# A change to a kernel

A Trainium2 kernel in raw Bass. Each change is traced through the code before it is run; then its result is given, and at the end why.

## The inputs

From the reference program:

~~~python
kernel_name = 'mk_gnn_resnorm_d2_gnn_r64_40e1db'
~~~

The reference program's inputs, by name, type and shape:

~~~text
x: float32 [100000, 32]
src: int32 [25000]
dst: int32 [25000]
edge_attr_3: float32 [25000, 3]
edge_weight: float32 [25000]
edge_weight1: float32 [25000, 1]
L0_gnn_W1: float32 [96, 32]
L0_gnn_b1: float32 [32]
L0_gnn_W2: float32 [32, 32]
L0_gnn_b2: float32 [32]
L0_gnn_W3: float32 [32, 32]
L0_gnn_b3: float32 [32]
L0_gnn_W4: float32 [32, 32]
L0_gnn_b4: float32 [32]
L1_gnn_w1: float32 [1, 64]
L1_gnn_b1: float32 [64]
L1_gnn_w2: float32 [64, 384]
L1_gnn_b2: float32 [384]
~~~

## The kernel

This version passes the check below. Parts that the changes do not touch are left out, as marked.

~~~python
from contextlib import ExitStack
from math import sqrt
import concourse.bass as bass
from concourse import mybir
F32 = mybir.dt.float32
I32 = mybir.dt.int32
ALU = mybir.AluOpType
ACT = mybir.ActivationFunctionType
AX_X = mybir.AxisListType.X
P = 128
N, E, D = 100000, 25000, 32
J = 4
WIN = P * J
NW = -(-N // WIN)
NPAD = NW * WIN
NT = -(-E // P)
U = 7
NG = NT // U
HALF = NT // 2
BW = 4
NB = NW // BW
BC = BW * P
PAD_NODE = N + P
EPS = 1e-5
HID, RC = 64, 384
# ... lines 26 to 32 left out
def count(g, per, off=0):
    i, k = g
    return i * (2 * per) + (k * per + off)
def slot_count(g, per):
    i, k = g
    return i * per + (k // 2 + 1) * per
def wait(eng, sem, value):
    if isinstance(value, int) and value <= 0:
        return
    eng.wait_ge(sem, value)
def over_pairs(eng, step, n):
    step((0, 0))
    step((0, 1))
    with eng.Fori(0, n // 2 - 1) as i:
        step((i, 2))
        step((i, 3))
    if n % 2:
        step((n // 2 - 1, 2))
def staged(eng, stages, n):
    lag = len(stages)
    def step(s, ends=False):
        for k in reversed(range(lag)):
            if stages[k] and (not ends or 0 <= s[1] - k < n):
                stages[k]((s[0], s[1] - k))
    peeled = lag + 1 + (lag + 1) % 2
    pairs = (n - peeled) // 2
    for s in range(peeled):
        step((0, s), ends=True)
    with eng.Fori(0, pairs) as i:
        step((i, peeled))
        step((i, peeled + 1))
    for s in range(peeled + 2 * pairs, n + lag - 1):
        step((0, s), ends=True)
def act_copy(act, out, in_):
    return act.activation(out, in_, ACT.Copy)
def wait_here(pool, sem, value, passed):
    if isinstance(value, int):
        return wait(pool, sem, value)
    pool.wait_ge(sem, value)
    pool.sem_inc(passed, 1)
class Chain:
    def __init__(self, eng, sem, per):
        self.eng, self.sem, self.per = eng, sem, per
    def begin(self, g):
        self.g, self.n = g, 0
    def mark(self, instruction):
        instruction.then_inc(self.sem, 1)
        self.n += 1
    def need(self, back=0):
        wait(self.eng, self.sem, count(self.g, self.per, self.n - back))
    def end(self):
        assert self.n == self.per, (self.n, self.per)
def gnn_kernel(nc, x, src, dst, ea, ew, ew1, W1, b1, W2, b2, W3, b3, W4, b4, rw1, rb1, rw2, rb2, out):
    x_w = x.rearrange("(w p j) f -> p w (j f)", p=P, j=J)
    out_w = out.rearrange("(w p j) f -> p w (j f)", p=P, j=J)
    def dram(name):
        return nc.dram_tensor(name, (NPAD, D), F32, kind="Internal").ap()
    def windows(a):
        return a.rearrange("(w p j) f -> p w (j f)", p=P, j=J)
    acc_in, acc_out, xc_d, x1_d = dram("acc_in"), dram("acc_out"), dram("xc_d"), dram("x1_d")
    acc_l1 = [dram("acc_l1a"), dram("acc_l1b")]
    with ExitStack() as ctx:
        def sb(name, shape, dt=F32):
            return ctx.enter_context(nc.sbuf_tensor(name, shape, dt))
        phase_1, phase_2 = ExitStack(), ExitStack()
        def sb1(name, shape, dt=F32):
            return phase_1.enter_context(nc.sbuf_tensor(name, shape, dt))
        def sb2(name, shape, dt=F32):
            return phase_2.enter_context(nc.sbuf_tensor(name, shape, dt))
        def sem(name):
            return ctx.enter_context(nc.semaphore(name))
        def pair(make, name, *a):
            return [make(f"{name}{h}", *a) for h in range(2)]
        res = sb("res", [P, NW, P])
        ident = sb("ident", [P, P])
        lower = sb("lower", [P, P])
        zeros = sb("zeros", [P, 512])
        neg_half = sb("neg_half", [P, BW * J])
        tr_i = sb("tr_i", [P, 1], I32)
        tr_f = sb("tr_f", [P, 1])
        key_f = sb("key_f", [P, 2, NT])
        key_i = sb("key_i", [P, 2, NT + U], I32)
        to_spare = sb("to_spare", [P, 2, NT])
        w1e = sb("w1e", [P, NT])
# ... lines 117 to 152 left out
        xcen = pair(sb1, "xcen", [P, U, P])
        phase_1.close()
        ld_a = pair(sb, "ld_a", [P, BC])
        ld_b = pair(sb, "ld_b", [P, BC])
        ld_c = pair(sb, "ld_c", [P, BC])
        pre = pair(sb, "pre", [P, BC])
        yc = pair(sb, "yc", [P, BC])
        ysq = pair(sb, "ysq", [P, BC])
        ssq = sb("ssq", [P, BW * J])
        rstd = sb("rstd", [P, BW * J])
        rz = pair(sb, "rz", [P, BW * J])
        vz = pair(sb, "vz", [P, BW * J])
        dz = pair(sb, "dz", [P, BW * J])
        hid = [pair(sb2, f"hid{n}_", [P, BC]) for n in range(4)]
        phase_2.close()
        arow = pair(sb, "arow", [HID, U * P])
        ht = pair(sb, "ht", [HID + 1, U * P])
        feat5 = sb("feat5", [P, U, 8, 5])
        fd = pair(sb, "fd", [P, U, 2, 8])
# ... lines 172 to 181 left out
        psum = [ctx.enter_context(nc.psum_tensor(f"bank{n}", [P, 512], F32)) for n in range(8)]
        def two_banks(n):
            return lambda k: psum[n + k // 4][:, (k % 4) * P:(k % 4 + 1) * P]
        s_const = sem("s_const")
        s_fill = sem("s_fill")
        s_wld = sem("s_wld")
        s_eld = sem("s_eld")
        s_zero = sem("s_zero")
        s_zero1 = sem("s_zero1")
        s_erow = sem("s_erow")
        s_ecol = sem("s_ecol")
        s_prep = sem("s_prep")
        s_passed = sem("s_passed")
# ... lines 195 to 222 left out
        m_pre = sem("m_pre")
        m_mm = [sem(f"m_mm{n}") for n in range(5)]
        m_act = [sem(f"m_act{n}") for n in range(4)]
        m_y = sem("m_y")
        m_sq = sem("m_sq")
        m_ssq = sem("m_ssq")
        m_var = sem("m_var")
        m_rs = sem("m_rs")
        m_x1 = sem("m_x1")
        m_st = sem("m_st")
        c_rows = pair(sem, "c_rows")
        c_arow = pair(sem, "c_arow")
        c_ones = sem("c_ones")
        c_gidx = sem("c_gidx")
# ... lines 237 to 251 left out
        z_n = sem("z_n")
        z_sum = sem("z_sum")
        z_dve = sem("z_dve")
        z_y = sem("z_y")
        z_sq = sem("z_sq")
        z_var = sem("z_var")
        z_root = sem("z_root")
        z_r = sem("z_r")
        z_out = sem("z_out")
        z_st = pair(sem, "z_st")
        def landed_3(g, c, more=0):
            i, k = g
            in_pair = [(h + t) % 2 for h in range(k % 2 + 1) for t in range(U)].count(c)
            return i * (16 * U) + 16 * ((k // 2) * U + in_pair + more)
        N_WLD = 16 * (8 * J + 5)
        @block.sync
        def _(sp):
            half = lambda a: a.rearrange("(c r) q -> r c q", c=2)
            sp.dma_start(idx_rows[:, 0], half(src)).then_inc(s_eld, 16)
            sp.dma_start(idx_rows[:, 1], half(dst)).then_inc(s_eld, 16)
            sp.dma_start(val_rows[:, 2], half(ew1)).then_inc(s_eld, 16)
            sp.dma_start(ea_rows[:, :, :], half(ea)).then_inc(s_eld, 16)
            sp.wait_ge(s_fill, 6)
            def load_1(g):
                h = g[1] % 2
                t0 = count(g, U)
                wait(sp, a_same, count(g, 2, -2))
                for rows, a in ((rows_s[h], src), (rows_d[h], dst)):
                    sp.dma_start(rows[:, :, :], a[bass.ds(t0, U), :].partition_broadcast(P)).then_inc(a_rows[h], 16)
                wait(sp, a_xt_p, count(g, 1, -1))
                wait(sp, a_xcen, count(g, 1, -1))
                sp.dma_start(xw[h][:, :, :], x_w[:, bass.ds(t0, U), :]).then_inc(a_xw[h], 16)
            load_1((0, 0))
            for n, wt in enumerate((W1[2 * D:3 * D, :], W2, W3, W4)):
                for j in range(J):
                    s = slice(D * j, D * j + D)
                    sp.dma_start((w1c, *wl)[n][s, s], wt).then_inc(s_wld, 16)
            for n, b in enumerate((b1, b2, b3, b4)):
                for j in range(J):
# ... lines 291 to 296 left out
            def store_1(g):
                h = g[1] % 2
                sp.wait_ge(a_xcen, count(g, 1, 1))
                sp.dma_start(windows(xc_d)[:, bass.ds(count(g, U), U), :], xcen[h][:, :, :]).then_inc(a_xst[h], 16)
            def step_1(g):
                load_1((g[0], g[1] + 1))
                store_1(g)
            step_1((0, 0))
            with sp.Fori(0, NG // 2 - 1) as i:
                step_1((i, 1))
                step_1((i, 2))
            store_1((0, NG - 1))
            for h in range(2):
                sp.wait_ge(a_xst[h], 16 * NG // 2)
            for s in a_sc:
                sp.wait_ge(s, 16 * NT)
            def load_2(b):
                h = b[1] % 2
                ws = bass.ds(count(b, BW), BW)
                wait(sp, m_pre, count(b, 1, -1))
                for buf, a in ((ld_a[h], acc_in), (ld_b[h], acc_out)):
                    sp.dma_start(buf[:, :].rearrange("p (w c) -> p w c", w=BW), windows(a)[:, ws, :]).then_inc(m_ld[h], 16)
            def load_xc_2(b):
                h = b[1] % 2
                ws = bass.ds(count(b, BW), BW)
                wait(sp, m_y, count(b, 1, -1))
                sp.dma_start(ld_c[h][:, :].rearrange("p (w c) -> p w c", w=BW), windows(xc_d)[:, ws, :]).then_inc(m_xc[h], 16)
            def store_2(b):
                ws = bass.ds(count(b, BW), BW)
                sp.wait_ge(m_x1, count(b, 1, 1))
                sp.dma_start(windows(x1_d)[:, ws, :], res[:, ws, :]).then_inc(m_st, 16)
            staged(sp, [load_2, None, None, None, None, load_xc_2] + [None] * 4 + [store_2], NB)
            def load_3(g):
                h = g[1] % 2
                t0 = count(g, U)
                wait(sp, c_same, count(g, 1, -1))
                sp.dma_start(rows_d[h][:, :, :], dst[bass.ds(t0, U), :].partition_broadcast(P)).then_inc(c_rows[h], 16)
                wait(sp, c_ht, count(g, 1, -1))
                sp.dma_start(arow[h][:, :].rearrange("p (t q) -> p t q", t=U),
                             ew[bass.ds(t0, U), :].partition_broadcast(HID)).then_inc(c_arow[h], 16)
            over_pairs(sp, load_3, NG)
            for s in c_sc:
                sp.wait_ge(s, 16 * NT // 2)
            def load_4(b):
                h = b[1] % 2
                wait(sp, z_sum, count(b, 1, -1))
                for buf, a in ((ld_a[h], acc_l1[0]), (ld_b[h], acc_l1[1])):
                    sp.dma_start(buf[:, :].rearrange("p (w c) -> p w c", w=BW),
                                 windows(a)[:, bass.ds(count(b, BW), BW), :]).then_inc(z_ld[h], 16)
            def store_4(b):
                h = b[1] % 2
                sp.wait_ge(z_out, count(b, 1, 1))
                sp.dma_start(out_w[:, bass.ds(count(b, BW), BW), :],
                             ysq[h][:, :].rearrange("p (w c) -> p w c", w=BW)).then_inc(z_st[h], 16)
            staged(sp, [load_4, None, None, None, None, store_4], NB)
            sp.wait_ge(z_st[0], 16 * (NB // 2 + 1))
            sp.wait_ge(z_st[1], 16 * (NB // 2))
        @block.gpsimd
        def _(pool):
            pool.memset(ident[:, :], 0.0).then_inc(s_const, 1)
            pool.memset(lower[:, :], 1.0).then_inc(s_const, 1)
            pool.iota(tr_i[:, :], [[0, 1]], base=N, channel_multiplier=1).then_inc(s_const, 1)
            pool.memset(neg_half[:, :], -0.5).then_inc(s_const, 1)
            pool.wait_ge(s_const, 4)
            pool.affine_select(out=ident[:, :], in_=ident[:, :], compare_op=ALU.not_equal, fill=1.0, base=0,
                               pattern=[[-1, P]], channel_multiplier=1).then_inc(s_const, 1)
            pool.affine_select(out=lower[:, :], in_=lower[:, :], compare_op=ALU.is_gt, fill=0.0, base=0,
                               pattern=[[-1, P]], channel_multiplier=1).then_inc(s_const, 1)
            def gather(h, c, k, table, sem_):
                pool.indirect_dma_start(gat[h][:, c, k, :], None, table,
                                        bass.IndirectOffsetOnAxis(ap=gidx[h][:, c, k:k + 1], axis=0)).then_inc(sem_, 16)
            def scatter_1(g, c, k):
                h = g[1] % 2
                wait_here(pool, a_sc[c], count(g, 16 * U, 16 * k), s_passed)
                pool.indirect_dma_start((acc_in, acc_out)[c], bass.IndirectOffsetOnAxis(ap=sidx[h][:, 1 - c, k:k + 1], axis=0),
                                        pay[h][:, c, k, :], None, compute_op=ALU.add).then_inc(a_sc[c], 16)
            def ready_1(g):
                wait_here(pool, a_pay, count(g, 1, 1), s_passed)
                wait_here(pool, a_sidx, count(g, 1, 1), s_passed)
            def step_1(g, first=False):
                h = g[1] % 2
                before = (g[0], g[1] - 2)
                wait_here(pool, a_idx, count(g, 1, 1), s_passed)
                wait_here(pool, a_wmsg, count(g, 1, -1), s_passed)
                for k in range(U):
                    gather(h, 0, k, x, a_gat[h])
                    if not first:
                        if k == 0:
                            ready_1(before)
                        scatter_1(before, 0, k)
                    gather(h, 1, k, x, a_gat[h])
                    if not first:
                        scatter_1(before, 1, k)
            step_1((0, 0), first=True)
            step_1((0, 1), first=True)
            pool.wait_ge(s_zero, 32)
            step_1((0, 2))
            step_1((0, 3))
# ... lines 395 to 404 left out
            pool.wait_ge(a_xw1, 2 * NG)
            def step_2(b):
                h = b[1] % 2
                pool.wait_ge(m_ld[h], slot_count(b, 32))
                wait(pool, m_mm[0], count(b, 1, -1))
                pool.tensor_tensor(ld_a[h][:, :], ld_a[h][:, :], ld_b[h][:, :], ALU.add).then_inc(m_sum1, 1)
                pool.wait_ge(m_sum1, count(b, 1, 1))
                pool.tensor_tensor(pre[h][:, :].rearrange("p (w c) -> p w c", w=BW), ld_a[h][:, :].rearrange("p (w c) -> p w c", w=BW),
                                   res[:, bass.ds(count(b, BW), BW), :], ALU.add).then_inc(m_pre, 1)
            def root_2(b):
                h = b[1] % 2
                pool.wait_ge(m_var, count(b, 1, 1))
                wait(pool, m_x1, count(b, 1, -1))
                pool.tensor_tensor(rz[h][:, :], vz[h][:, :], neg_half[:, :], ALU.pow).then_inc(m_rs, 1)
            staged(pool, [step_2] + [None] * 7 + [root_2], NB)
            def scatter_3(g, k):
                h = g[1] % 2
                c = (h + k) % 2
                earlier_3 = [(h + a) % 2 for a in range(k)].count(c)
                wait_here(pool, c_sc[c], landed_3((g[0], g[1] - 1), c, earlier_3), s_passed)
                pool.indirect_dma_start(acc_l1[c], bass.IndirectOffsetOnAxis(ap=sidx[h][:, 0, k:k + 1], axis=0),
                                        pay1[h][:, k, :], None, compute_op=ALU.add).then_inc(c_sc[c], 16)
            def step_3(g, first=False):
                h = g[1] % 2
                before = (g[0], g[1] - 2)
                wait_here(pool, c_gidx, count(g, 1, 1), s_passed)
                wait_here(pool, c_fk, count(g, 1, -1), s_passed)
                for k in range(U):
                    gather(h, 0, k, x1_d, c_gat[h])
                    if not first:
                        if k == 0:
                            wait_here(pool, c_pay, count(before, 1, 1), s_passed)
                            wait_here(pool, c_sidx, count(before, 1, 1), s_passed)
                        scatter_3(before, k)
            pool.wait_ge(m_st, 16 * NB)
            pool.wait_ge(s_zero1, 32)
            step_3((0, 0), first=True)
            step_3((0, 1), first=True)
# ... lines 443 to 452 left out
            for s in c_sc:
                pool.wait_ge(s, 16 * NT // 2)
            def add_4(b):
                h = b[1] % 2
                pool.wait_ge(z_ld[h], slot_count(b, 32))
                wait(pool, z_y, count(b, 1, -1))
                pool.tensor_tensor(pre[h][:, :], ld_a[h][:, :], ld_b[h][:, :], ALU.add).then_inc(z_sum, 1)
            def norm_4(b):
                h = b[1] % 2
                pool.wait_ge(z_r, count(b, 1, 1))
                wait(pool, z_st[h], slot_count(b, 16) - 16)
                pool.tensor_tensor(ysq[h][:, :].rearrange("p (n f) -> p n f", f=D), yc[h][:, :].rearrange("p (n f) -> p n f", f=D),
                                   rz[h][:, :].unsqueeze(2).broadcast_to([P, BW * J, D]), ALU.mult).then_inc(z_out, 1)
            staged(pool, [add_4, None, None, norm_4], NB)
        @block.scalar
        def _(act):
            act.wait_ge(s_fill, 1)
            for n, a in enumerate((acc_in, acc_out, *acc_l1)):
                act.dma_start(a.rearrange("(p a c) f -> p a (c f)", p=P, c=16),
                              zeros[:, :].unsqueeze(1).broadcast_to([P, NPAD // P // 16, 512])
                              ).then_inc(s_zero if n < 2 else s_zero1, 16)
            act.wait_ge(s_sum, 1)
            act.activation(rnorm[:, :], rsum[:, :], ACT.Sqrt).then_inc(s_norm, 1)
            act.wait_ge(s_wld, N_WLD)
            def step_1(g):
                h = g[1] % 2
                act.wait_ge(a_xt_p, count(g, 1, 1))
                wait(act, a_xw1_p, count(g, 1))
                act_copy(act, xt[:, 0:4, :], psum[0][:, :]).then_inc(a_xt, 1)
                act_copy(act, xt[:, 4:U, :], psum[1][:, 0:3 * P]).then_inc(a_xt, 1)
                act.wait_ge(a_msg_p, count(g, 1, 1))
                wait(act, a_pay_p, count(g, 1))
                act_copy(act, msg_t[:, 0:4, :], psum[2][0:2 * D, :]).then_inc(a_msg, 1)
                act_copy(act, msg_t[:, 4:U, :], psum[3][0:2 * D, 0:3 * P]).then_inc(a_msg, 1)
                act.wait_ge(a_xw1_p, count(g, 1, 1))
                w0 = count(g, U)
                act_copy(act, res[:, bass.ds(w0, 4), :], psum[4][:, :].rearrange("p (w c) -> p w c", w=4)).then_inc(a_xw1, 1)
                act_copy(act, res[:, bass.ds(w0 + 4, 3), :], psum[5][:, 0:3 * P].rearrange("p (w c) -> p w c", w=3)).then_inc(a_xw1, 1)
                act.wait_ge(a_pay_p, count(g, 1, 1))
                for s in a_sc:
                    wait(act, s, count(g, 16 * U, -16 * U))
                act_copy(act, pay[h][:, 0], psum[6][:, 0:U * D].rearrange("p (t f) -> p t f", t=U))
                act_copy(act, pay[h][:, 1], psum[7][:, 0:U * D].rearrange("p (t f) -> p t f", t=U)).then_inc(a_pay, 1)
            over_pairs(act, step_1, NG)
            def tanh(n, b):
                h = b[1] % 2
                act.wait_ge(m_mm[n], count(b, 1, 1))
                wait(act, m_mm[n + 1], count(b, 1, -1))
                act.activation(hid[n][h][:, :], psum[n][:, :], ACT.Tanh, bias=bias[:, n:n + 1]).then_inc(m_act[n], 1)
            def square_2(b):
                h = b[1] % 2
                act.wait_ge(m_y, count(b, 1, 1))
                wait(act, m_x1, count(b, 1, -1))
                act.activation(ysq[h][:, :], yc[h][:, :], ACT.Square, scale=D ** -0.5).then_inc(m_sq, 1)
            staged(act, [lambda b, n=n: tanh(n, b) for n in range(4)] + [None, square_2], NB)
            def step_3(g):
                h = g[1] % 2
                act.wait_ge(c_arow[h], slot_count(g, 16))
                wait(act, c_r, count(g, U, -U))
                act.activation(ht[h][0:HID, :], arow[h][:, :], ACT.Relu, bias=rw1c[:, 1:2], scale=rw1c[:, 0:1]).then_inc(c_ht, 1)
                act.wait_ge(c_gat[h], slot_count(g, 16 * U))
                wait(act, c_fk, count(g, 1))
                vec = gat[h][:, 0, :, 8:32].rearrange("p t (v i) -> p t v i", i=3)
                act_copy(act, feat5[:, :, :, 0:3], vec)
                act_copy(act, feat5[:, :, :, 3:5], vec[:, :, :, 0:2])
                wait(act, c_use, count(g, U, -U))
                act_copy(act, fd[h][:, :, 0, :], gat[h][:, 0, :, 0:8])
                for i in range(3):
                    last = act_copy(act, fk[h][:, :, i, 0, :], vec[:, :, :, i])
                last.then_inc(c_feat, 1)
            def copy_3(g):
                h = g[1] % 2
                act.wait_ge(c_pay_p, count(g, 1, 1))
                for c in range(2):
                    wait(act, c_sc[c], landed_3((g[0], g[1] - 2), c))
                act_copy(act, pay1[h][:, :, :], psum[7][:, 0:U * D].rearrange("p (t f) -> p t f", t=U)).then_inc(c_pay, 1)
            step_3((0, 0))
            step_3((0, 1))
            copy_3((0, 0))
            with act.Fori(0, NG // 2 - 1) as i:
                step_3((i, 2))
                copy_3((i, 1))
                step_3((i, 3))
                copy_3((i, 2))
            copy_3((0, NG - 1))
            def square_4(b):
                h = b[1] % 2
                act.wait_ge(z_y, count(b, 1, 1))
                wait(act, z_var, count(b, 1, -1))
                act.activation(ld_c[h][:, :], yc[h][:, :], ACT.Square, scale=D ** -0.5).then_inc(z_sq, 1)
            def root_4(b):
                h = b[1] % 2
                act.wait_ge(z_var, count(b, 1, 1))
                wait(act, z_r, count(b, 1, -1))
                act.activation(dz[h][:, :], vz[h][:, :], ACT.Sqrt).then_inc(z_root, 1)
            staged(act, [square_4, root_4], NB)
        @block.tensor
        def _(pe):
            pe.wait_ge(s_const, 6)
            pe.wait_ge(s_erow, 1)
            for n in range(6):
                for c in range(2):
                    col = (n % 2) * NT + c * HALF
                    ins = pe.transpose(psum[n // 2][:, col:col + HALF], val_rows[:, n, c, :], ident[0:HALF, 0:HALF])
            ins.then_inc(s_ecol, 1)
            pe.wait_ge(s_ready, 1)
            pe.wait_ge(s_wld, N_WLD)
            def step_1(g):
                h = g[1] % 2
                pe.wait_ge(a_xw[h], slot_count(g, 16))
                wait(pe, a_xt, count(g, 2))
                for k in range(U):
                    ins = pe.transpose(two_banks(0)(k), xw[h][:, k, :], ident[:, :])
                ins.then_inc(a_xt_p, 1)
                pe.wait_ge(a_xt, count(g, 2, 2))
                wait(pe, a_xw1, count(g, 2))
                for k in range(U):
                    ins = pe.matmul(two_banks(4)(k), xt[:, k, :], w1c[:, :], start=True, stop=True)
                ins.then_inc(a_xw1_p, 1)
                pe.wait_ge(a_same, count(g, 2, 2))
                pe.wait_ge(a_wmsg, count(g, 1, 1))
                wait(pe, a_msg, count(g, 2))
                for k in range(U):
                    for c in range(2):
                        ins = pe.matmul(two_banks(2)(k)[D * c:D * c + D, :], wmsg[:, c, k, :], same[:, 1 - c, k, :],
                                        start=True, stop=True)
                ins.then_inc(a_msg_p, 1)
                pe.wait_ge(a_msg, count(g, 2, 2))
                wait(pe, a_pay, count(g, 1))
                for c in range(2):
                    for k in range(U):
                        ins = pe.matmul(psum[6 + c][:, D * k:D * k + D], msg_t[D * c:D * c + D, k, :],
                                        w1ab[D * c:D * c + D, :], start=True, stop=True)
                ins.then_inc(a_pay_p, 1)
# ... lines 587 to 597 left out
            def layer(n, b):
                h = b[1] % 2
                pe.wait_ge(m_act[n - 1], count(b, 1, 1))
                wait(pe, m_act[n], count(b, 1))
                pe.matmul(psum[n][:, :], wl[n - 1][:, :], hid[n - 1][h][:, :], start=True, stop=True).then_inc(m_mm[n], 1)
            def back(b):
                h = b[1] % 2
                pe.wait_ge(m_act[3], count(b, 1, 1))
                wait(pe, m_y, count(b, 1))
                for w in range(BW):
                    ins = pe.matmul(psum[4][:, P * w:P * w + P], hid[3][h][:, P * w:P * w + P], centre[:, :],
# ... lines 609 to 612 left out
            for s in m_act:
                pe.wait_ge(s, NB)
            pe.wait_ge(m_y, NB)
            pe.wait_ge(c_ones, 2)
            def radial(g, k):
# ... lines 618 to 621 left out
                pe.matmul(psum[k][:, 0:RC], ht[h][:, P * k:P * k + P], rw[:, :, :].rearrange("p a b -> p (a b)"),
                          start=True, stop=True).then_inc(c_r, 1)
            def sum_3(g):
                h = g[1] % 2
# ... lines 626 to 630 left out
                ins.then_inc(c_pay_p, 1)
            def step_3(g, first=False):
                for k in range(U):
                    radial(g, k)
                    if k == 2 and not first:
                        sum_3((g[0], g[1] - 1))
# ... lines 637 to 643 left out
        def _(dve):
            dve.memset(zeros[:, :], 0.0).then_inc(s_fill, 1)
            for t in (w1c, *wl):
                dve.memset(t[:, :], 0.0).then_inc(s_fill, 1)
            dve.memset(centre[:, :], 0.0).then_inc(s_fill, 1)
            dve.memset(key_i[:, :, NT:NT + U], 0).then_inc(s_fill, 1)
            dve.memset(sdst_all[:, NT:NT + U], 0).then_inc(s_fill, 1)
            dve.wait_ge(s_fill, 8)
            for j in range(J):
                s = slice(D * j, D * j + D)
                dve.memset(centre[s, s], -1.0 / D).then_inc(s_fill, 1)
            dve.wait_ge(s_fill, 12)
            dve.wait_ge(s_const, 6)
            dve.tensor_tensor(centred[:, :], centre[:, :], ident[:, :], ALU.add).then_inc(s_fill, 1)
            dve.wait_ge(s_fill, 13)
            dve.tensor_copy(centre[:, :], centred[:, :]).then_inc(s_fill, 1)
            dve.tensor_copy(tr_f[:, :], tr_i[:, :]).then_inc(s_fill, 1)
            dve.wait_ge(s_eld, 64)
            dve.tensor_copy(val_rows[:, 0:2], idx_rows[:, :, :, :])
            e3 = ea_rows[:, :, :].rearrange("r c (q i) -> r c q i", i=3)
# ... lines 664 to 679 left out
            prep.need()
            dve.tensor_reduce(rsum[:, :], relsq[:, :, :], AX_X, ALU.add).then_inc(s_sum, 1)
            dve.wait_ge(s_norm, 1)
            prep.mark(dve.reciprocal(rinv[:, :], rnorm[:, :]))
# ... lines 684 to 693 left out
            def step_1(g):
                h = g[1] % 2
                t0 = count(g, U)
                ts = bass.ds(t0, U)
                ch.begin(g)
                dve.wait_ge(a_rows[h], slot_count(g, 32))
                wait(dve, a_msg_p, count(g, 1))
                for c, rows in enumerate((rows_s[h], rows_d[h])):
                    dve.tensor_tensor(same[:, c], rows[:, :, :], key_f[:, c, ts].unsqueeze(2).broadcast_to([P, U, P]),
                                      ALU.is_equal).then_inc(a_same, 1)
                dve.wait_ge(a_same, count(g, 2, 2))
                for c in range(2):
                    ch.mark(dve.tensor_tensor(earlier[:, c], same[:, c], lower[:, :].unsqueeze(1).broadcast_to([P, U, P]), ALU.mult))
                ch.need()
                ch.mark(dve.tensor_reduce(dups[:, :, :], earlier[:, :, :, :], AX_X, ALU.add))
                ch.need()
                ch.mark(dve.scalar_tensor_tensor(out=spare_step[:, :, :], in0=dups[:, :, :], scalar=1.0,
                                                 in1=to_spare[:, :, ts], op0=ALU.min, op1=ALU.mult))
                ch.need()
                ch.mark(dve.tensor_tensor(row_f[:, :, :], spare_step[:, :, :], key_f[:, :, ts], ALU.add))
                ch.need()
                wait(dve, a_gat[1 - h], slot_count((g[0], g[1] - 1), 32 * U))
                dve.tensor_copy(gidx[1 - h][:, :, :], key_i[:, :, bass.ds(t0 + U, U)]).then_inc(a_idx, 1)
                dve.wait_ge(a_xw[h], slot_count(g, 16))
                xn = xw[h][:, :, :].rearrange("p w (j f) -> p (w j) f", f=D)
                ch.mark(dve.tensor_reduce(xmean[:, :], xn, AX_X, ALU.add))
                ch.need()
                wait(dve, a_xst[h], slot_count(g, 16) - 16)
                dve.scalar_tensor_tensor(out=xcen[h][:, :, :].rearrange("p w (j f) -> p (w j) f", f=D),
                                         in0=xmean[:, :].unsqueeze(2).broadcast_to([P, U * J, D]), scalar=-1.0 / D, in1=xn,
                                         op0=ALU.mult, op1=ALU.add).then_inc(a_xcen, 1)
                dve.wait_ge(a_gat[h], slot_count(g, 32 * U))
                dve.tensor_tensor(wmsg[:, :, :, :], gat[h][:, :, :, :],
                                  w1e[:, ts].unsqueeze(1).unsqueeze(3).broadcast_to([P, 2, U, D]), ALU.mult
                                  ).then_inc(a_wmsg, 1)
                for s in a_sc:
                    wait(dve, s, count(g, 16 * U, -16 * U))
                dve.tensor_copy(sdst_all[:, ts], row_f[:, 1, :])
                dve.tensor_copy(sidx[h][:, :, :], row_f[:, :, :]).then_inc(a_sidx, 1)
                ch.end()
# ... lines 734 to 740 left out
            dve.tensor_scalar(rw[:, 8:16, 8:16], b11[:, :, :, 2], C_11_2, None, ALU.mult)
            dve.tensor_scalar(rw[:, 16:24, 8:16], b11[:, :, :, 1], C_11_1, None, ALU.mult)
            dve.tensor_scalar(rw_t[:, :, :], b11[:, :, :, 2], -C_11_2 / 3.0, None, ALU.mult).then_inc(s_wchain, 1)
            dve.wait_ge(s_wchain, 1)
            dve.scalar_tensor_tensor(out=rw[:, 16:24, 0:8], in0=b11[:, :, :, 0], scalar=C_11_0, in1=rw_t[:, :, :],
                                     op0=ALU.mult, op1=ALU.add).then_inc(s_wprep, 1)
            def nodes(a):
                return a.rearrange("p (n f) -> p n f", f=D)
            def add_2(b):
                h = b[1] % 2
                dve.wait_ge(m_mm[4], count(b, 1, 1))
                dve.wait_ge(m_xc[h], slot_count(b, 16))
                wait(dve, m_x1, count(b, 1, -1))
                dve.tensor_tensor(yc[h][:, :], psum[4][:, :], ld_c[h][:, :], ALU.add).then_inc(m_y, 1)
            def var_2(b):
                h = b[1] % 2
                dve.wait_ge(m_sq, count(b, 1, 1))
                dve.tensor_reduce(ssq[:, :], nodes(ysq[h][:, :]), AX_X, ALU.add).then_inc(m_ssq, 1)
                dve.wait_ge(m_ssq, count(b, 1, 1))
                wait(dve, m_rs, count(b, 1, -1))
                dve.tensor_scalar(vz[h][:, :], ssq[:, :], EPS, None, ALU.add).then_inc(m_var, 1)
            def scale_2(b):
                h = b[1] % 2
                dve.wait_ge(m_rs, count(b, 1, 1))
                dve.tensor_tensor(res[:, bass.ds(count(b, BW), BW), :].rearrange("p w (j f) -> p (w j) f", f=D), nodes(yc[h][:, :]),
                                  rz[h][:, :].unsqueeze(2).broadcast_to([P, BW * J, D]), ALU.mult).then_inc(m_x1, 1)
            staged(dve, [add_2, var_2, scale_2], NB)
            for h in range(2):
                dve.memset(ht[h][HID:HID + 1, :], 1.0).then_inc(c_ones, 1)
            dve.tensor_copy(gidx[0][:, 0, :], key_i[:, 0, 0:U]).then_inc(c_gidx, 1)
            cch = Chain(dve, c_dve, 2)
            def reduce_3(g, k):
                q = k % 2
                dve.wait_ge(c_use, count(g, U, k + 1))
                dve.tensor_reduce(red_s[:, k, :], prod_s[q][:, :, :], AX_X, ALU.add)
                dve.tensor_reduce(red_v[:, k, :, :], prod_v[q][:, :, :, :], AX_X, ALU.add).then_inc(c_red, 1)
            def step_3(g):
                h = g[1] % 2
                t0 = count(g, U)
                ts = bass.ds(t0, U)
                cch.begin(g)
                wait(dve, c_gat[1 - h], slot_count((g[0], g[1] - 1), 16 * U))
                dve.tensor_copy(gidx[1 - h][:, 0, :], key_i[:, 0, bass.ds(t0 + U, U)]).then_inc(c_gidx, 1)
                dve.wait_ge(c_rows[h], slot_count(g, 16))
                wait(dve, c_pay_p, count(g, 1, -1))
                dve.tensor_tensor(same[:, h], rows_d[h][:, :, :], key_f[:, 1, ts].unsqueeze(2).broadcast_to([P, U, P]),
                                  ALU.is_equal).then_inc(c_same, 1)
                dve.wait_ge(c_feat, count(g, 1, 1))
                def along(a):
                    return dir5[:, ts, a:a + 3].unsqueeze(2).broadcast_to([P, U, 8, 3])
                dve.tensor_tensor(dprod[:, :, :, :], feat5[:, :, :, 0:3], along(0), ALU.mult)
                dve.tensor_tensor(kp[:, 0], feat5[:, :, :, 2:5], along(1), ALU.mult)
                cch.mark(dve.tensor_tensor(kp[:, 1], feat5[:, :, :, 1:4], along(2), ALU.mult))
                cch.need()
                dve.tensor_reduce(fd[h][:, :, 1, :], dprod[:, :, :, :], AX_X, ALU.add)
                dve.tensor_tensor(fk[h][:, :, :, 1, :].rearrange("p t i v -> p t v i"), kp[:, 0], kp[:, 1],
                                  ALU.subtract).then_inc(c_fk, 1)
                dve.wait_ge(c_fk, count(g, 1, 1))
                for k in range(U):
                    q = k % 2
                    dve.wait_ge(c_r, count(g, U, k + 1))
                    wait(dve, c_red, count(g, U, max(k - 1, 0)))
                    r_s = psum[k][:, 0:256].rearrange("p (u v) -> p u v", v=16)
                    r_v = psum[k][:, 256:384].rearrange("p (u v) -> p u v", v=16)
                    dve.tensor_tensor(prod_s[q][:, :, :], r_s, fd[h][:, k].rearrange("p a v -> p (a v)").unsqueeze(1).broadcast_to([P, 16, 16]),
                                      ALU.mult)
                    dve.tensor_tensor(prod_v[q][:, :, :, :], r_v.unsqueeze(2).broadcast_to([P, 8, 3, 16]),
                                      fk[h][:, k].rearrange("p i a v -> p i (a v)").unsqueeze(1).broadcast_to([P, 8, 3, 16]),
                                      ALU.mult).then_inc(c_use, 1)
                    if k >= 1:
                        reduce_3(g, k - 1)
                reduce_3(g, U - 1)
                dve.wait_ge(c_red, count(g, U, U))
                cch.mark(dve.tensor_tensor(rq[:, :, :, :], red_s[:, :, 8:16].unsqueeze(3).broadcast_to([P, U, 8, 3]), along(0), ALU.mult))
                cch.need()
                dve.tensor_copy(msg1[h][:, :, 0:8], red_s[:, :, 0:8])
                dve.tensor_tensor(msg1[h][:, :, 8:32].rearrange("p t (u i) -> p t u i", i=3), rq[:, :, :, :], red_v[:, :, :, :],
                                  ALU.add).then_inc(c_msg, 1)
                for c in range(2):
                    wait(dve, c_sc[c], landed_3((g[0], g[1] - 2), c))
                dve.tensor_copy(sidx[h][:, 0, :], sdst_all[:, ts]).then_inc(c_sidx, 1)
                cch.end()
            over_pairs(dve, step_3, NG)
            zch = Chain(dve, z_dve, 2)
            def add_4(b):
                h = b[1] % 2
                r = res[:, bass.ds(count(b, BW), BW), :]
                zch.begin(b)
                dve.wait_ge(z_sum, count(b, 1, 1))
                wait(dve, z_out, count(b, 1, -1))
                wait(dve, z_sq, count(b, 1, -1))
                zch.mark(dve.tensor_tensor(pre[h][:, :].rearrange("p (w c) -> p w c", w=BW),
                                           pre[h][:, :].rearrange("p (w c) -> p w c", w=BW), r, ALU.add))
                zch.need()
                zch.mark(dve.tensor_reduce(ssq[:, :], nodes(pre[h][:, :]), AX_X, ALU.add))
                zch.need()
                dve.scalar_tensor_tensor(out=nodes(yc[h][:, :]), in0=ssq[:, :].unsqueeze(2).broadcast_to([P, BW * J, D]),
                                         scalar=-1.0 / D, in1=nodes(pre[h][:, :]), op0=ALU.mult, op1=ALU.add).then_inc(z_y, 1)
                zch.end()
            def norm_4(b):
                h = b[1] % 2
                dve.wait_ge(z_sq, count(b, 1, 1))
                dve.tensor_reduce(rstd[:, :], nodes(ld_c[h][:, :]), AX_X, ALU.add).then_inc(z_n, 1)
                dve.wait_ge(z_n, count(b, 1, 1))
                dve.tensor_scalar(vz[h][:, :], rstd[:, :], EPS, None, ALU.add).then_inc(z_var, 1)
            def inverse_4(b):
                h = b[1] % 2
                dve.wait_ge(z_root, count(b, 1, 1))
                wait(dve, z_out, count(b, 1, -1))
                dve.reciprocal(rz[h][:, :], dz[h][:, :]).then_inc(z_r, 1)
            staged(dve, [add_4, norm_4, inverse_4], NB)
_INS = ["x", "src", "dst", "edge_attr_3", "edge_weight", "edge_weight1",
        "L0_gnn_W1", "L0_gnn_b1", "L0_gnn_W2", "L0_gnn_b2", "L0_gnn_W3", "L0_gnn_b3", "L0_gnn_W4", "L0_gnn_b4",
        "L1_gnn_w1", "L1_gnn_b1", "L1_gnn_w2", "L1_gnn_b2"]
def kernel(**inputs):
    import numpy as np
    import concourse.bacc as bacc
# ... lines 858 to 874 left out
    for n in _INS:
        v = np.ascontiguousarray(a[n])
        arrays[f"in_{n}"] = v
        args.append(nc.dram_tensor(f"in_{n}", v.shape, mybir.dt.from_np(v.dtype), kind="ExternalInput").ap())
    out = nc.dram_tensor("out", (NPAD, D), F32, kind="ExternalOutput").ap()
# ... lines 880 to 883 left out
~~~

## The check

Each version is built for the chip and then run in the instruction-level simulator with its race detector on. The run must end, and the outputs must be finite and agree with the reference within bounds. A version can fail by a data race, a semaphore race, a deadlock, NaN or inf, wrong values, a read of memory that it has not written, or a refusal by the build. The simulator fills memory that was never written with NaN and refuses most reads of bytes that still belong to an earlier tile. The race detector takes semaphore waits and drains, with what follows from them, as order. Queue order serves between TensorE's matmuls and transposes, except in the row-tile case below; on another engine it does not order a compute instruction's write after an earlier compute instruction's read, whatever the distance. It also counts as data races, when nothing orders them, two engines on one PSUM bank and 32-partition quadrant, reads included; two matmuls from different row tiles of one tiling mode into one bank and quadrant; and two Pool instructions in which different Q7 cores both read or both write the same 16 partitions, the cores being counted from each operand's start partition. A wait on an engine's compute instruction covers its earlier compute instructions. Most reads of SBUF or PSUM bytes last written under another tensor's name are refused, padding included.

## Change 1, to the kernel above

~~~diff
--- before.py
+++ after.py
@@ -107,7 +107,6 @@
         ident = sb("ident", [P, P])
         lower = sb("lower", [P, P])
         zeros = sb("zeros", [P, 512])
-        neg_half = sb("neg_half", [P, BW * J])
         tr_i = sb("tr_i", [P, 1], I32)
         tr_f = sb("tr_f", [P, 1])
         key_f = sb("key_f", [P, 2, NT])
@@ -156,13 +155,14 @@
         ld_b = pair(sb, "ld_b", [P, BC])
         ld_c = pair(sb, "ld_c", [P, BC])
         pre = pair(sb, "pre", [P, BC])
-        yc = pair(sb, "yc", [P, BC])
         ysq = pair(sb, "ysq", [P, BC])
         ssq = sb("ssq", [P, BW * J])
+        vps = sb("vps", [P, BW * J])
         rstd = sb("rstd", [P, BW * J])
-        rz = pair(sb, "rz", [P, BW * J])
-        vz = pair(sb, "vz", [P, BW * J])
-        dz = pair(sb, "dz", [P, BW * J])
+        var = sb("var", [P, NB, BW * J])
+        dev = sb("dev", [P, NB, BW * J])
+        rsd = sb("rsd", [P, NB, BW * J])
+        newton = pair(sb, "newton", [P, BW * J])
         hid = [pair(sb2, f"hid{n}_", [P, BC]) for n in range(4)]
         phase_2.close()
         arow = pair(sb, "arow", [HID, U * P])
@@ -185,6 +185,7 @@
         s_const = sem("s_const")
         s_fill = sem("s_fill")
         s_wld = sem("s_wld")
+        s_first = sem("s_first")
         s_eld = sem("s_eld")
         s_zero = sem("s_zero")
         s_zero1 = sem("s_zero1")
@@ -226,8 +227,7 @@
         m_y = sem("m_y")
         m_sq = sem("m_sq")
         m_ssq = sem("m_ssq")
-        m_var = sem("m_var")
-        m_rs = sem("m_rs")
+        m_dve = sem("m_dve")
         m_x1 = sem("m_x1")
         m_st = sem("m_st")
         c_rows = pair(sem, "c_rows")
@@ -259,6 +259,16 @@
         z_r = sem("z_r")
         z_out = sem("z_out")
         z_st = pair(sem, "z_st")
+        def wins(a):
+            return a.rearrange("p (w c) -> p w c", w=BW)
+        def nodes(a):
+            return a.rearrange("p (n f) -> p n f", f=D)
+        def batch(b):
+            return res[:, bass.ds(count(b, BW), BW), :]
+        def rows(b):
+            return batch(b).rearrange("p w (j f) -> p (w j) f", f=D)
+        def small(a, b):
+            return a[:, bass.ds(count(b, 1), 1), :].rearrange("p o n -> p (o n)")
         def landed_3(g, c, more=0):
             i, k = g
             in_pair = [(h + t) % 2 for h in range(k % 2 + 1) for t in range(U)].count(c)
@@ -281,6 +291,8 @@
                 wait(sp, a_xt_p, count(g, 1, -1))
                 wait(sp, a_xcen, count(g, 1, -1))
                 sp.dma_start(xw[h][:, :, :], x_w[:, bass.ds(t0, U), :]).then_inc(a_xw[h], 16)
+            sp.wait_ge(s_eld, 64)
+            sp.sem_inc(s_first, 1)
             load_1((0, 0))
             for n, wt in enumerate((W1[2 * D:3 * D, :], W2, W3, W4)):
                 for j in range(J):
@@ -306,6 +318,9 @@
                 step_1((i, 1))
                 step_1((i, 2))
             store_1((0, NG - 1))
+            for a in acc_l1:
+                sp.dma_start(a.rearrange("(p a c) f -> p a (c f)", p=P, c=16),
+                             zeros[:, :].unsqueeze(1).broadcast_to([P, NPAD // P // 16, 512])).then_inc(s_zero1, 16)
             for h in range(2):
                 sp.wait_ge(a_xst[h], 16 * NG // 2)
             for s in a_sc:
@@ -348,7 +363,7 @@
                 sp.wait_ge(z_out, count(b, 1, 1))
                 sp.dma_start(out_w[:, bass.ds(count(b, BW), BW), :],
                              ysq[h][:, :].rearrange("p (w c) -> p w c", w=BW)).then_inc(z_st[h], 16)
-            staged(sp, [load_4, None, None, None, None, store_4], NB)
+            staged(sp, [load_4] + [None] * 5 + [store_4], NB)
             sp.wait_ge(z_st[0], 16 * (NB // 2 + 1))
             sp.wait_ge(z_st[1], 16 * (NB // 2))
         @block.gpsimd
@@ -356,8 +371,7 @@
             pool.memset(ident[:, :], 0.0).then_inc(s_const, 1)
             pool.memset(lower[:, :], 1.0).then_inc(s_const, 1)
             pool.iota(tr_i[:, :], [[0, 1]], base=N, channel_multiplier=1).then_inc(s_const, 1)
-            pool.memset(neg_half[:, :], -0.5).then_inc(s_const, 1)
-            pool.wait_ge(s_const, 4)
+            pool.wait_ge(s_const, 3)
             pool.affine_select(out=ident[:, :], in_=ident[:, :], compare_op=ALU.not_equal, fill=1.0, base=0,
                                pattern=[[-1, P]], channel_multiplier=1).then_inc(s_const, 1)
             pool.affine_select(out=lower[:, :], in_=lower[:, :], compare_op=ALU.is_gt, fill=0.0, base=0,
@@ -411,12 +425,7 @@
                 pool.wait_ge(m_sum1, count(b, 1, 1))
                 pool.tensor_tensor(pre[h][:, :].rearrange("p (w c) -> p w c", w=BW), ld_a[h][:, :].rearrange("p (w c) -> p w c", w=BW),
                                    res[:, bass.ds(count(b, BW), BW), :], ALU.add).then_inc(m_pre, 1)
-            def root_2(b):
-                h = b[1] % 2
-                pool.wait_ge(m_var, count(b, 1, 1))
-                wait(pool, m_x1, count(b, 1, -1))
-                pool.tensor_tensor(rz[h][:, :], vz[h][:, :], neg_half[:, :], ALU.pow).then_inc(m_rs, 1)
-            staged(pool, [step_2] + [None] * 7 + [root_2], NB)
+            over_pairs(pool, step_2, NB)
             def scatter_3(g, k):
                 h = g[1] % 2
                 c = (h + k) % 2
@@ -461,16 +470,18 @@
                 h = b[1] % 2
                 pool.wait_ge(z_r, count(b, 1, 1))
                 wait(pool, z_st[h], slot_count(b, 16) - 16)
-                pool.tensor_tensor(ysq[h][:, :].rearrange("p (n f) -> p n f", f=D), yc[h][:, :].rearrange("p (n f) -> p n f", f=D),
-                                   rz[h][:, :].unsqueeze(2).broadcast_to([P, BW * J, D]), ALU.mult).then_inc(z_out, 1)
-            staged(pool, [add_4, None, None, norm_4], NB)
+                pool.tensor_tensor(nodes(ysq[h][:, :]), rows(b), small(rsd, b).unsqueeze(2).broadcast_to([P, BW * J, D]),
+                                   ALU.mult).then_inc(z_out, 1)
+            staged(pool, [add_4, None, None, None, norm_4], NB)
         @block.scalar
         def _(act):
+            def clear(accs, done):
+                for a in accs:
+                    act.dma_start(a.rearrange("(p a c) f -> p a (c f)", p=P, c=16),
+                                  zeros[:, :].unsqueeze(1).broadcast_to([P, NPAD // P // 16, 512])).then_inc(done, 16)
             act.wait_ge(s_fill, 1)
-            for n, a in enumerate((acc_in, acc_out, *acc_l1)):
-                act.dma_start(a.rearrange("(p a c) f -> p a (c f)", p=P, c=16),
-                              zeros[:, :].unsqueeze(1).broadcast_to([P, NPAD // P // 16, 512])
-                              ).then_inc(s_zero if n < 2 else s_zero1, 16)
+            act.wait_ge(s_first, 1)
+            clear((acc_in, acc_out), s_zero)
             act.wait_ge(s_sum, 1)
             act.activation(rnorm[:, :], rsum[:, :], ACT.Sqrt).then_inc(s_norm, 1)
             act.wait_ge(s_wld, N_WLD)
@@ -502,14 +513,16 @@
             def square_2(b):
                 h = b[1] % 2
                 act.wait_ge(m_y, count(b, 1, 1))
-                wait(act, m_x1, count(b, 1, -1))
-                act.activation(ysq[h][:, :], yc[h][:, :], ACT.Square, scale=D ** -0.5).then_inc(m_sq, 1)
+                wait(act, m_ssq, count(b, 1, -1))
+                act.activation(wins(ysq[h][:, :]), batch(b), ACT.Square, scale=D ** -0.5).then_inc(m_sq, 1)
             staged(act, [lambda b, n=n: tanh(n, b) for n in range(4)] + [None, square_2], NB)
-            def step_3(g):
+            def hidden_3(g):
                 h = g[1] % 2
                 act.wait_ge(c_arow[h], slot_count(g, 16))
                 wait(act, c_r, count(g, U, -U))
                 act.activation(ht[h][0:HID, :], arow[h][:, :], ACT.Relu, bias=rw1c[:, 1:2], scale=rw1c[:, 0:1]).then_inc(c_ht, 1)
+            def features_3(g):
+                h = g[1] % 2
                 act.wait_ge(c_gat[h], slot_count(g, 16 * U))
                 wait(act, c_fk, count(g, 1))
                 vec = gat[h][:, 0, :, 8:32].rearrange("p t (v i) -> p t v i", i=3)
@@ -526,29 +539,29 @@
                 for c in range(2):
                     wait(act, c_sc[c], landed_3((g[0], g[1] - 2), c))
                 act_copy(act, pay1[h][:, :, :], psum[7][:, 0:U * D].rearrange("p (t f) -> p t f", t=U)).then_inc(c_pay, 1)
-            step_3((0, 0))
+            def step_3(g, first=False):
+                hidden_3(g)
+                if not first:
+                    copy_3((g[0], g[1] - 1))
+                features_3(g)
+            step_3((0, 0), first=True)
             step_3((0, 1))
-            copy_3((0, 0))
             with act.Fori(0, NG // 2 - 1) as i:
                 step_3((i, 2))
-                copy_3((i, 1))
                 step_3((i, 3))
-                copy_3((i, 2))
             copy_3((0, NG - 1))
             def square_4(b):
                 h = b[1] % 2
                 act.wait_ge(z_y, count(b, 1, 1))
                 wait(act, z_var, count(b, 1, -1))
-                act.activation(ld_c[h][:, :], yc[h][:, :], ACT.Square, scale=D ** -0.5).then_inc(z_sq, 1)
+                act.activation(wins(ld_c[h][:, :]), batch(b), ACT.Square, scale=D ** -0.5).then_inc(z_sq, 1)
             def root_4(b):
-                h = b[1] % 2
                 act.wait_ge(z_var, count(b, 1, 1))
-                wait(act, z_r, count(b, 1, -1))
-                act.activation(dz[h][:, :], vz[h][:, :], ACT.Sqrt).then_inc(z_root, 1)
-            staged(act, [square_4, root_4], NB)
+                act.activation(small(dev, b), small(var, b), ACT.Sqrt).then_inc(z_root, 1)
+            staged(act, [square_4, None, root_4], NB)
         @block.tensor
         def _(pe):
-            pe.wait_ge(s_const, 6)
+            pe.wait_ge(s_const, 5)
             pe.wait_ge(s_erow, 1)
             for n in range(6):
                 for c in range(2):
@@ -653,7 +666,7 @@
                 s = slice(D * j, D * j + D)
                 dve.memset(centre[s, s], -1.0 / D).then_inc(s_fill, 1)
             dve.wait_ge(s_fill, 12)
-            dve.wait_ge(s_const, 6)
+            dve.wait_ge(s_const, 5)
             dve.tensor_tensor(centred[:, :], centre[:, :], ident[:, :], ALU.add).then_inc(s_fill, 1)
             dve.wait_ge(s_fill, 13)
             dve.tensor_copy(centre[:, :], centred[:, :]).then_inc(s_fill, 1)
@@ -744,27 +757,33 @@
             dve.wait_ge(s_wchain, 1)
             dve.scalar_tensor_tensor(out=rw[:, 16:24, 0:8], in0=b11[:, :, :, 0], scalar=C_11_0, in1=rw_t[:, :, :],
                                      op0=ALU.mult, op1=ALU.add).then_inc(s_wprep, 1)
-            def nodes(a):
-                return a.rearrange("p (n f) -> p n f", f=D)
             def add_2(b):
                 h = b[1] % 2
                 dve.wait_ge(m_mm[4], count(b, 1, 1))
                 dve.wait_ge(m_xc[h], slot_count(b, 16))
-                wait(dve, m_x1, count(b, 1, -1))
-                dve.tensor_tensor(yc[h][:, :], psum[4][:, :], ld_c[h][:, :], ALU.add).then_inc(m_y, 1)
-            def var_2(b):
-                h = b[1] % 2
+                dve.tensor_tensor(batch(b), wins(psum[4][:, :]), wins(ld_c[h][:, :]), ALU.add).then_inc(m_y, 1)
+            mch = Chain(dve, m_dve, 11)
+            def root_2(b):
+                h = b[1] % 2
+                mch.begin(b)
                 dve.wait_ge(m_sq, count(b, 1, 1))
                 dve.tensor_reduce(ssq[:, :], nodes(ysq[h][:, :]), AX_X, ALU.add).then_inc(m_ssq, 1)
                 dve.wait_ge(m_ssq, count(b, 1, 1))
-                wait(dve, m_rs, count(b, 1, -1))
-                dve.tensor_scalar(vz[h][:, :], ssq[:, :], EPS, None, ALU.add).then_inc(m_var, 1)
-            def scale_2(b):
-                h = b[1] % 2
-                dve.wait_ge(m_rs, count(b, 1, 1))
-                dve.tensor_tensor(res[:, bass.ds(count(b, BW), BW), :].rearrange("p w (j f) -> p (w j) f", f=D), nodes(yc[h][:, :]),
-                                  rz[h][:, :].unsqueeze(2).broadcast_to([P, BW * J, D]), ALU.mult).then_inc(m_x1, 1)
-            staged(dve, [add_2, var_2, scale_2], NB)
+                v, y, t = vps[:, :], newton[0], newton[1]
+                mch.mark(dve.tensor_scalar(v, ssq[:, :], EPS, None, ALU.add))
+                mch.need()
+                mch.mark(dve.tensor_scalar(y[:, :].bitcast(I32), v.bitcast(I32), -0.5, float(0x5f3759df), ALU.mult, ALU.add))
+                for _ in range(3):
+                    mch.need()
+                    mch.mark(dve.tensor_tensor(t[:, :], y[:, :], y[:, :], ALU.mult))
+                    mch.need()
+                    mch.mark(dve.scalar_tensor_tensor(out=t[:, :], in0=t[:, :], scalar=-0.5, in1=v, op0=ALU.mult, op1=ALU.mult))
+                    mch.need()
+                    mch.mark(dve.scalar_tensor_tensor(out=y[:, :], in0=t[:, :], scalar=1.5, in1=y[:, :], op0=ALU.add, op1=ALU.mult))
+                mch.need()
+                dve.tensor_tensor(rows(b), rows(b), y[:, :].unsqueeze(2).broadcast_to([P, BW * J, D]), ALU.mult).then_inc(m_x1, 1)
+                mch.end()
+            staged(dve, [add_2, None, root_2], NB)
             for h in range(2):
                 dve.memset(ht[h][HID:HID + 1, :], 1.0).then_inc(c_ones, 1)
             dve.tensor_copy(gidx[0][:, 0, :], key_i[:, 0, 0:U]).then_inc(c_gidx, 1)
@@ -824,31 +843,26 @@
             zch = Chain(dve, z_dve, 2)
             def add_4(b):
                 h = b[1] % 2
-                r = res[:, bass.ds(count(b, BW), BW), :]
                 zch.begin(b)
                 dve.wait_ge(z_sum, count(b, 1, 1))
-                wait(dve, z_out, count(b, 1, -1))
-                wait(dve, z_sq, count(b, 1, -1))
-                zch.mark(dve.tensor_tensor(pre[h][:, :].rearrange("p (w c) -> p w c", w=BW),
-                                           pre[h][:, :].rearrange("p (w c) -> p w c", w=BW), r, ALU.add))
+                zch.mark(dve.tensor_tensor(wins(pre[h][:, :]), wins(pre[h][:, :]), batch(b), ALU.add))
                 zch.need()
                 zch.mark(dve.tensor_reduce(ssq[:, :], nodes(pre[h][:, :]), AX_X, ALU.add))
                 zch.need()
-                dve.scalar_tensor_tensor(out=nodes(yc[h][:, :]), in0=ssq[:, :].unsqueeze(2).broadcast_to([P, BW * J, D]),
+                dve.scalar_tensor_tensor(out=rows(b), in0=ssq[:, :].unsqueeze(2).broadcast_to([P, BW * J, D]),
                                          scalar=-1.0 / D, in1=nodes(pre[h][:, :]), op0=ALU.mult, op1=ALU.add).then_inc(z_y, 1)
                 zch.end()
-            def norm_4(b):
+            def var_4(b):
                 h = b[1] % 2
                 dve.wait_ge(z_sq, count(b, 1, 1))
+                wait(dve, z_var, count(b, 1))
                 dve.tensor_reduce(rstd[:, :], nodes(ld_c[h][:, :]), AX_X, ALU.add).then_inc(z_n, 1)
                 dve.wait_ge(z_n, count(b, 1, 1))
-                dve.tensor_scalar(vz[h][:, :], rstd[:, :], EPS, None, ALU.add).then_inc(z_var, 1)
+                dve.tensor_scalar(small(var, b), rstd[:, :], EPS, None, ALU.add).then_inc(z_var, 1)
             def inverse_4(b):
-                h = b[1] % 2
                 dve.wait_ge(z_root, count(b, 1, 1))
-                wait(dve, z_out, count(b, 1, -1))
-                dve.reciprocal(rz[h][:, :], dz[h][:, :]).then_inc(z_r, 1)
-            staged(dve, [add_4, norm_4, inverse_4], NB)
+                dve.reciprocal(small(rsd, b), small(dev, b)).then_inc(z_r, 1)
+            staged(dve, [add_4, None, var_4, None, inverse_4], NB)
 _INS = ["x", "src", "dst", "edge_attr_3", "edge_weight", "edge_weight1",
         "L0_gnn_W1", "L0_gnn_b1", "L0_gnn_W2", "L0_gnn_b2", "L0_gnn_W3", "L0_gnn_b3", "L0_gnn_W4", "L0_gnn_b4",
         "L1_gnn_w1", "L1_gnn_b1", "L1_gnn_w2", "L1_gnn_b2"]
~~~

### Trace

**Step 1, the diff in order.**
- `neg_half`, `yc`, `rz`, `vz` and `dz` go. `vps`, `newton` (pair), and `var`, `dev`, `rsd` as `[P, NB, 16]` arrive.
- Semaphores: `m_var` and `m_rs` out, `m_dve` and `s_first` in. The helpers `wins`, `nodes`, `batch`, `rows` and `small` are added.
- SP: waits `s_eld` 64, then increments `s_first`; clears `acc_l1` after `store_1`; `store_4` lag goes from 5 to 6.
- Pool: three constants instead of four; `root_2` gone and `step_2` under `over_pairs`; `norm_4` lag goes from 3 to 4.
- ACT: `clear` after `s_first`; squares read `res`; phase 3 split and reordered; `root_4` lag 2.
- PE and DVE wait `s_const` 5.
- DVE: `add_2` writes `res`; `root_2` is a Newton chain of 11 marks; phase 4 has new lags and per-batch small tensors.

**Step 2, constants and start.** NW = 196, NB = 49, NT = 196, NG = 28. `s_const`: three first increments, `pool.wait_ge(s_const, 3)`, then two selects, giving 5. Both printed waits of 6 became 5. `s_eld` gets 4 × 16 = 64, so SP passes and ACT's `s_first` wait ends. SP first needs `s_fill` 6, which DVE supplies from memsets that wait on nothing. No cycle here.

**Step 3, moved clears.** Are `zeros` written before SP reads them? The zeros memset is the first `s_fill` increment and SP waited for 6. Two DMAs give `s_zero1` 32, and `pool.wait_ge(s_zero1, 32)` precedes the `acc_l1` scatters. Only the full total is waited for, as the Trainium skill's DMA page requires.

**Step 4, space.** Added: 3 × 49 × 64 = 9408, plus 64 and 128, is 9600 B. Removed: `yc` 4096, six small 384, `neg_half` 64, is 4544 B. Growth is 5056 B per partition. Left-out allocations prevent a total. Printed, `res` takes 100352 B and the phase 2 working set (`ld_*`, `pre`, `ysq`, `hid`) 36864 B, so nothing printed nears the limit.

**Step 5, `over_pairs(pool, step_2, NB)`.** Batches 0 and 1, then 23 trips covering 2 to 47, then `(23, 2)`, which is 46 + 2 = 48. `slot_count((23, 2), 32)` = 23·32 + 64 = 800 = 25·32, the even-slot total. Complete.

**Step 6, `res` reused in phase 2.** Can `add_2(b)` overwrite `batch(b)` while Pool still reads it for `pre`? `m_mm[4]` at b+1 comes through the layers behind `hid[3]`, `m_mm[0]` and `pre`. The `m_pre` wait on PE is left out, but `pre` is PE's input there and that code is untouched. ACT reads the batch after `m_y` b+1. The in-place multiply comes after `m_sq` b+1, so ACT's read precedes the write. `store_2` waits `m_x1` b+1. `ysq[h]`: `square_2(b)` waits `m_ssq` b-1, hence batch b-2's reduce is over. `ld_c[h]` refills on `m_y` b-1.

**Step 7, Newton chain.** Marks: 1 + 1 + 3·3 = 11 = `per`. `ssq` in batch b is written after mark 1 of b-1 was waited for by `need`. The final multiply of b-1 reads `y` and has no `m_x1` wait on DVE; does mark 2 of b race with it? `dve.wait_ge(m_ssq, count(b, 1, 1))` waits on a DVE reduce issued after that multiply, and such a wait covers earlier instructions. It also covers `t` and `vps`. Every read in the chain follows a `need()` or, for `ssq`, the `m_ssq` wait, so the stale same-engine read warned of in the Trainium skill's VectorE page does not arise.

**Step 8, Newton values.** The bit trick computes -0.5·i + 0x5f3759df in fp32 on int32 values. The ALU is fp32, exact only below 2^24, so near 1.6e9 the rounding is about 64 units of the last bits, about 1e-5 relative in the seed. Seed error 3.4% becomes 0.17%, then about 5e-6, then fp32 rounding. The formula is (−0.5·y²·v + 1.5)·y, right for v > 0, and EPS ensures that. The bitcasts keep 4-byte elements and the tensor names, so all reads are of written bytes.

**Step 9, phase 2 progress.** DVE step s does `root_2(s-2)` then `add_2(s)`. For s = 10, `root_2(8)` needs `square_2(8)` at ACT step 13, ahead of `tanh(3, 10)` in that same step. `square_2(8)` needs `m_y` 9 (DVE step 8) and `m_ssq` 7 (`root_2(6)`, DVE step 8, first). SP's `store_2(8)` at step 18 needs `add_2(9)`, whose xc load was step 14. At the end, `root_2(48)` needs only ACT's `square_2(48)`. No cycle.

**Step 10, phase 3 order.** ACT now runs `hidden_3(g)`, `copy_3(g-1)`, `features_3(g)`. Can `copy_3(g-1)` block itself? PE emits `sum_3(g-1)` after `radial(g, 2)`, which needs `ht` of g, already made by `hidden_3(g)`. `c_msg` of g-1 needs `features_3(g-1)`, done earlier. Its `c_sc` wait asks for scatters of g-3, issued in Pool step g-1, which need `c_pay` g-2 from `copy_3(g-3)`. `features_3(g)` needs Pool step g's gathers; these pass scatters of g-2 that need `c_pay` g-1 from `copy_3(g-2)`, ACT step g-1. First trip: `copy_3((0, 0))` has negative `landed_3` values and skips. Loop trips pass `(i, 1)` and `(i, 2)`, and the end does 27: all 28. `radial` and `sum_3` are partly left out.

**Step 11, phase 4 data.** `pre[h]` refill waits `z_y` b-1. `ssq` is rewritten after a `need` on an instruction later than the previous `z_y` one. `rows(b)` is written after its read as `batch(b)` was waited for. `rstd`: `wait(dve, z_var, count(b, 1))` closes its reuse. `ld_c[h]`: ACT waits `z_var` b-1. `var`, `dev` and `rsd` have one slice per batch, so the dropped slot waits lose nothing, and each slice is written before `z_var`, `z_root`, `z_r`. Pool's `z_r` wait covers the earlier DVE write of `rows(b)`; `ysq[h]` waits `z_st[h]`.

**Step 12, phase 4 progress.** Pool `norm_4(b)` at step b+4 needs `inverse_4(b)` at DVE step b+4, needing `root_4(b)` at ACT step b+2 and `var_4(b)` at DVE step b+2. DVE reaches that after `add_4(b+1)`, fed by Pool step b+1. SP stores at b+6. With lag 5, peeled is 6, pairs 21, tail 48 to 52: 49 batches with parity kept.

**Step 13, names and operands.** `rows` as loop variable in `load_1` and in DVE `step_1` is local there. Pool operands are all in SBUF, and `rows(b)` merges w and j at stride 32.

**Step 14, weighing.** No fault was found. The riskiest new access is the write of `newton[0]` over the previous batch's unwaited read, closed by `dve.wait_ge(m_ssq, count(b, 1, 1))`. Residual risk is the unformed space total. The forecast is a pass.

Verdict before the run: it passes the check (chance of passing: 84 in 100).

### Result

The version passed the check.

## Why change 1 passed

A near version failed with a data race:

~~~text
RaceCondition: Single-core race (core 0)
WRITE(rstd) without proper synchronization with prior op READ(rstd) which is DVE instruction #2473, but this WRITE is only synchronized with DVE instructions through #2472.
Prior Instruction I-3981 : DVE TensorScalarPtr wait:S[z_n]>=48 out=[dt.float32@var_set+752:[[784, 128], [1, 16]]] in=[dt.float32@rstd_set:[[16, 128], [1, 16]], 0.00001] op0=AluOpType.add reverse0=False op1=AluOpType.bypass reverse1=False apply_transpose=False is_tensor_scalar_addr=False is_scalar_tensor_tensor=False is_tensor_tensor_scan=False negate_second_output=False  update:S[z_var]++1
[cut]
~~~

From that version to this one:

~~~diff
--- before.py
+++ after.py
@@ -846,14 +846,15 @@
                 zch.begin(b)
                 dve.wait_ge(z_sum, count(b, 1, 1))
-                zch.mark(dve.tensor_tensor(batch(b), wins(pre[h][:, :]), batch(b), ALU.add))
+                zch.mark(dve.tensor_tensor(wins(pre[h][:, :]), wins(pre[h][:, :]), batch(b), ALU.add))
                 zch.need()
-                zch.mark(dve.tensor_reduce(ssq[:, :], rows(b), AX_X, ALU.add))
+                zch.mark(dve.tensor_reduce(ssq[:, :], nodes(pre[h][:, :]), AX_X, ALU.add))
                 zch.need()
                 dve.scalar_tensor_tensor(out=rows(b), in0=ssq[:, :].unsqueeze(2).broadcast_to([P, BW * J, D]),
-                                         scalar=-1.0 / D, in1=rows(b), op0=ALU.mult, op1=ALU.add).then_inc(z_y, 1)
+                                         scalar=-1.0 / D, in1=nodes(pre[h][:, :]), op0=ALU.mult, op1=ALU.add).then_inc(z_y, 1)
                 zch.end()
             def var_4(b):
                 h = b[1] % 2
                 dve.wait_ge(z_sq, count(b, 1, 1))
+                wait(dve, z_var, count(b, 1))
                 dve.tensor_reduce(rstd[:, :], nodes(ld_c[h][:, :]), AX_X, ALU.add).then_inc(z_n, 1)
                 dve.wait_ge(z_n, count(b, 1, 1))
~~~

The easiest break is reuse of the single buffer `rstd` in `var_4`. Its reduce for batch b overwrites what batch b-1's `tensor_scalar` reads. `wait(dve, z_var, count(b, 1))` holds it: for batch 48 it waits for 48, the increment on batch 47's read.

In steady trips `add_4` also runs between two `var_4` calls, and its `zch.need()` waits on a later DVE instruction, which covers the read. With `var_4` at lag 2, batch 47 runs in step 49 and batch 48 in step 50. The last `add_4` ran in step 48, so only `inverse_4(46)` comes between, and its `z_root` wait reaches back no further than batch 46's `z_var`. `z_sq` does not help, because `square_4(48)` asks `z_var` only for 47.

The near version lacks that wait. Its prior read waits `S[z_n]>=48` and writes `var_set+752`; 752 = 47·16, so it is batch 47. The message does not print the overwriting instruction, but the reduce in `var_4` is the only printed write of `rstd`, and after batch 47's read only batch 48's is left. DVE was known only through #2472, the read being #2473. The add, reduce and centring lines of `add_4` that also differ do not touch `rstd`.

The old kernel had `norm_4` at lag 1, so `add_4(48)` followed `norm_4(47)` in step 48. The deciding rule is the check's: queue order outside TensorE does not order a compute instruction's write after an earlier compute instruction's read.

On a chip. No chip run of this version is shown, and a pass in the simulator leaves that open.

The trace in hindsight. The forecast was right. Step 11 decided it, naming `wait(dve, z_var, count(b, 1))` as what closes the reuse of `rstd`. Step 11 did not run the tail, steps 49 and 50, which makes that wait necessary. Step 14 ranked the `newton[0]` write as riskiest; the near run broke at `rstd` instead. Step 4 left the space total open because allocations are left out, and the passing build settles it. Step 10 rested partly on unseen parts of `radial` and `sum_3`, and step 6 on the left-out `m_pre` wait on PE; the run meets no fault there. The Newton accuracy of step 8 is settled for the check's inputs by the pass.

To carry over. When a stage's lag in a software pipeline is raised, check each single-buffered temporary in the drain steps, where an earlier stage no longer runs between two uses and its semaphore wait no longer orders the next write after the last read.
